# A change to a kernel

A Trainium2 kernel in raw Bass. Each change is traced through the code before it is run; then its result is given, and at the end why.

## The inputs

From the reference program:

~~~python
kernel_name = 'mk_sandwich_d4_jaxref_r8_18dee2'
~~~

The reference program's inputs, by name, type and shape:

~~~text
L0_attn_x: float32 [8, 256, 128]
L0_attn_qkv_w: float32 [128, 384]
L0_attn_qkv_b: float32 [384]
L0_attn_out_w: float32 [128, 128]
L0_attn_out_b: float32 [128]
L0_ffn_sg: float32 [352, 128]
L0_ffn_su: float32 [352, 128]
L0_ffn_sd: float32 [128, 352]
L0_ffn_rg: float32 [7, 352, 128]
L0_ffn_ru: float32 [7, 352, 128]
L0_ffn_rd: float32 [7, 128, 352]
L0_ffn_wr: float32 [7, 128]
L0_ffn_rb: float32 [7]
L1_attn_w_qkv: float32 [128, 384]
L1_attn_w_out: float32 [128, 128]
L1_attn_b_out: float32 [128]
L1_ffn_Wp1: float32 [128, 128]
L1_ffn_bp1: float32 [128]
L1_ffn_Wp2: float32 [128, 8]
L1_ffn_bp2: float32 [8]
L1_ffn_W1: float32 [8, 128, 256]
L1_ffn_b1: float32 [8, 256]
L1_ffn_W2: float32 [8, 256, 128]
L1_ffn_b2: float32 [8, 128]
L1_ffn_Wo: float32 [128, 128]
L1_ffn_bo: float32 [128]
L2_attn_Wq: float32 [128, 1024]
L2_attn_Wk: float32 [128, 256]
L2_attn_Wv: float32 [128, 256]
L2_attn_Wpost: float32 [1024, 128]
L2_ffn_Wp1: float32 [128, 128]
L2_ffn_bp1: float32 [128]
L2_ffn_Wp2: float32 [128, 8]
L2_ffn_bp2: float32 [8]
L2_ffn_W1: float32 [8, 128, 256]
L2_ffn_b1: float32 [8, 256]
L2_ffn_W2: float32 [8, 256, 128]
L2_ffn_b2: float32 [8, 128]
L2_ffn_Wo: float32 [128, 128]
L2_ffn_bo: float32 [128]
L3_attn_Wq: float32 [128, 128]
L3_attn_Wk: float32 [128, 128]
L3_attn_Wv: float32 [128, 128]
L3_attn_Wo: float32 [128, 128]
L3_ffn_centroid: float32 [8, 128]
L3_ffn_Wg: float32 [8, 128, 342]
L3_ffn_bg: float32 [8, 342]
L3_ffn_W1: float32 [8, 128, 342]
L3_ffn_b1: float32 [8, 342]
L3_ffn_W2: float32 [8, 342, 128]
L3_ffn_b2: float32 [8, 128]
~~~

## The kernel

This version passes the check below. Parts that the changes do not touch are left out, as marked.

~~~python
from contextlib import ExitStack
import math
import numpy as np
import concourse.bass as bass
from concourse import mybir
F32 = mybir.dt.float32
F32R = mybir.dt.float32r
U32 = mybir.dt.uint32
I32 = mybir.dt.int32
BF16 = mybir.dt.bfloat16
ALU = mybir.AluOpType
ACT = mybir.ActivationFunctionType
AX = mybir.AxisListType.X
P = 128
# ... lines 15 to 17 left out
TILES = SEQS * T
# ... lines 19 to 27 left out
NE = 8
F_EXP = {0: 352, 3: 342}
FC = 3
RT = 4
RUN = RT * P
RUNS = TILES // RT
DEPTH = 2
class Signal:
    def __init__(self, sem, per):
        self.sem, self.per = sem, per
    def credit(self, eng):
        eng.sem_inc(self.sem, DEPTH * self.per)
# ... lines 40 to 42 left out
def own_wait(eng, sem):
    eng.sem_inc(sem, 1)
# ... lines 45 to 65 left out
def issue(part):
    for _ in part:
        pass
# ... lines 69 to 102 left out
        self.ps = ctx.enter_context(nc.psum_tensor(f"{name}_banks", [P, 8, BANK], F32))
# ... lines 104 to 122 left out
class Norm:
    def __init__(self, st, name, n):
        self.n = n
        self.waited = st.dve_waited
        self.stats = st.sb(f"{name}_stats", [P, n, 6])
# ... lines 128 to 133 left out
    def moments(self, nc, dve, chain, src):
        for j in range(self.n):
            last = nc.vector.bn_stats(self.stats[:, j, :], src(j))
# ... lines 137 to 139 left out
        for j in range(self.n):
            last = nc.vector.bn_aggr(self.mean_var[:, j, :], self.stats[:, j, :])
# ... lines 142 to 152 left out
def add_normed(nc, dve, chain, norm, i, x, tile0, f):
    dve.wait_ge(norm.rstd_ready.sem, norm.rstd_ready.at(i, 1))
    for j in range(norm.n):
        last = norm.apply(nc, j, f[:, j, :], f[:, j, :])
    last.then_inc(chain.next(), 1)
    dve.wait_ge(chain.sem, chain.so_far())
    for j in range(norm.n):
        last = nc.vector.tensor_tensor(x[:, tile0 + j, :], x[:, tile0 + j, :], f[:, j, :], ALU.add)
# ... lines 161 to 169 left out
class Ahead:
    def __init__(self, nc, st, g, n):
        self.nc, self.st, self.g, self.n, self.a = nc, st, g, n, g.ahead
        self.stats_done, self.mv_done, self.var_ready, self.rstd_ready, self.y_done = (st.sem(f"ahead_{k}") for k in (
            "stats_done", "mv_done", "var_ready", "rstd_ready", "y_done"))
    def stats(self, dve, some):
        for t in some:
            self.nc.vector.bn_stats(self.a["stats"][:, t, :], self.g.x[:, t, :]).then_inc(self.stats_done, 1)
    def variance(self, dve):
        dve.wait_ge(self.stats_done, self.n)
        own_wait(dve, self.st.dve_waited)
        for t in range(self.n):
            last = self.nc.vector.bn_aggr(self.a["mv"][:, t, :], self.a["stats"][:, t, :])
# ... lines 183 to 207 left out
class Selected:
    def __init__(self, nc, st, g, key, done, y, yT, hT, rT, f, t, banks, turn_banks=2, nav_banks=2,
# ... lines 210 to 223 left out
        self.stats = {k: st.sb(f"s_{k}_stats", [P, SEQS, T, 6]) for k in ("in", "out")}
# ... lines 225 to 227 left out
        (self.bo_ready, self.in_var, self.in_rstd, self.y_ready, self.yb_ready, self.yT_ps,
# ... lines 229 to 247 left out
    def in_stats(self, dve, i):
        dve.wait_ge(self.done, i + 1)
        for j in range(T):
            last = self.nc.vector.bn_stats(self.stats["in"][:, i, j, :], self.x[:, i * T + j, :])
        last.then_inc(self.in_stats_done, 1)
    def in_variance(self, dve, k):
# ... lines 254 to 256 left out
        for i in of:
            for j in range(T):
                last = self.nc.vector.bn_aggr(self.mv["in"][:, i, j, :], self.stats["in"][:, i, j, :])
# ... lines 260 to 268 left out
    def normed(self, dve, i):
        k = [i in of for of in self.together].index(True)
        dve.wait_ge(self.in_rstd, k + 1)
# ... lines 272 to 292 left out
    def out_stats(self, dve, i):
        dve.wait_ge(self.f_ready, i + 1)
        for j in range(T):
            last = self.nc.vector.bn_stats(self.stats["out"][:, i, j, :], self.f[i % 4][:, j, :])
        last.then_inc(self.out_stats_done, 1)
    def out_moments(self, dve, i):
        dve.wait_ge(self.out_stats_done, i + 1)
        own_wait(dve, self.st.dve_waited)
        for j in range(T):
            last = self.nc.vector.bn_aggr(self.mv["out"][:, i, j, :], self.stats["out"][:, i, j, :])
# ... lines 303 to 314 left out
    def in_power(self, pool, k):
# ... lines 316 to 318 left out
        self.nc.gpsimd.tensor_tensor(self.rstd["in"][:, some, :], self.var["in"][:, some, :],
                                     self.g.minus_half[:, 0:len(of) * T].rearrange("p (i t) -> p i t", t=T),
                                     ALU.pow).then_inc(self.in_rstd, 1)
# ... lines 322 to 361 left out
    def turned(self, pe, i):
        pe.wait_ge(self.y_ready, i + 1)
        before = i + 1 - self.turn_banks if i < SEQS - 1 else i
        if before > 0:
            pe.wait_ge(self.yT_ready, before)
        for j in range(T):
            last = self.nc.tensor.transpose(self.turn_bank(i)[:, j * P:(j + 1) * P], self.y[i][:, j, :], self.g.ident[:, :])
# ... lines 369 to 409 left out
def attention8(nc, g, layer, key, prefetch=None, background=None, spare=None, ffn_key=None, experts_dram=None,
# ... lines 411 to 420 left out
    with ExitStack() as ctx:
        st = Stage(nc, ctx, f"a{layer}")
        ps = st.ps
# ... lines 424 to 428 left out
        y = [g.ahead["y"][:, k * T:(k + 1) * T, :] for k in range(2)]
# ... lines 430 to 445 left out
        stats = {k: st.sb(f"{k}_stats", [P, SEQS, T, 6]) for k in ("in", "out")}
# ... lines 447 to 451 left out
        (in_var, in_rstd, y_ready, yT_ps, yT_ready, qk_ps, cos_ready, rot_ps, rot_ready, qk_ready, hi_ready, lo_ready, v_ps,
         v_ready, stack_ps, stack_ready) = (st.sem(n) for n in (
             "in_var", "in_rstd", "y_ready", "yT_ps", "yT_ready", "qk_ps", "cos_ready", "rot_ps", "rot_ready", "qk_ready",
# ... lines 455 to 460 left out
        ahead = Ahead(nc, st, g, RT if causal else T)
# ... lines 462 to 521 left out
        def _(pool):
# ... lines 523 to 545 left out
            def step(s, u):
# ... lines 547 to 555 left out
                if u == DI + 2 and i0 == 0 and rope:
                    pool.sem_inc(in_rstd, 1)
                elif u == (1 if causal else DI + 2) and i0 in valid:
                    pool.wait_ge(in_var, i0 + 1)
                    nc.gpsimd.tensor_tensor(rstd["in"][:, i0, :], var["in"][:, i0, :], g.minus_half[:, 0:T],
                                            ALU.pow).then_inc(in_rstd, 1)
# ... lines 562 to 596 left out
            for s in range(SLOTS):
                for u in range(S):
# ... lines 599 to 601 left out
                    if causal and s == LASTS + 4 and u == MP:
                        ahead.power(pool)
            pool.wait_ge(x_done, SEQS)
            if ffn_key:
# ... lines 606 to 608 left out
                for i in range(1, SEQS):
                    ffn.out_power(pool, i)
                    ffn.residual(pool, i - 1)
                    if i == 5:
                        ahead.power(pool)
# ... lines 614 to 618 left out
        def _(dve):
            def operands():
# ... lines 621 to 623 left out
                if causal:
                    dve.wait_ge(g.loaded["first"], 32)
                    nc.vector.tensor_copy(masks[:, :, :], g.masks[:, 0:1, :])
                    nc.vector.tensor_copy(ident16[:, :], g.ident[:, :]).then_inc(masks_ready, 1)
            def row_stats(k, i, src):
                for j in range(T):
                    last = nc.vector.bn_stats(stats[k][:, i, j, :], src(j))
                last.then_inc(stats_ready[k], 1)
            def variance(k, i, done):
                dve.wait_ge(stats_ready[k], i + 1)
                own_wait(dve, st.dve_waited)
                for j in range(T):
                    last = nc.vector.bn_aggr(mv[k][:, i, j, :], stats[k][:, i, j, :])
# ... lines 637 to 662 left out
            def step(s, u):
# ... lines 664 to 711 left out
                if u == DY and i0 in valid and (causal or i0):
                    dve.wait_ge(in_rstd, i0 + 1)
# ... lines 714 to 782 left out
            if rope:
                dve.sem_inc(y_ready, 1)
                dve.sem_inc(stats_ready["in"], 1)
                dve.sem_inc(in_var, 1)
                operands()
            for s in range(SLOTS):
                for u in range(S):
# ... lines 790 to 792 left out
                    if causal and s == LASTS + 4 and u == MP:
                        dve.wait_ge(x_done, RT // T)
                        ahead.stats(dve, range(RT))
                        ahead.variance(dve)
            if causal:
                dve.wait_ge(ahead.var_ready, 1)
            if ffn_key:
# ... lines 800 to 806 left out
                for i in range(2, SEQS):
# ... lines 808 to 811 left out
                    if i == 5:
                        ahead.stats(dve, range(T))
                    if i == 6:
                        ahead.variance(dve)
                ffn.out_moments(dve, LASTS)
                ffn.added(dve, LASTS - 1)
                ahead.normed(dve)
                ffn.added(dve, LASTS)
                dve.wait_ge(ahead.y_done, 1)
# ... lines 821 to 955 left out
        def _(pe):
# ... lines 957 to 959 left out
            def busy(n, bank):
                for _ in range(n):
                    mm(ps[:, bank, 0:P], g.ident[:, :], g.ident[:, :], start=True, stop=True)
# ... lines 963 to 1069 left out
            def row_maxima(i, h):
                pe.wait_ge(rowmax_ready, S * i + (h + 1) * HS)
                j = 2 * pair(i, h)
                for t in range(T):
                    last = nc.tensor.transpose(ps[0:2 * NG, h, t * P:(t + 1) * P], rowmax[i % 2][:, t, HG * j:HG * j + 2 * HG],
                                               g.ident[:, :])
                last.then_inc(max_ps, 1)
            def step(s, u):
                ip, i1, i2, i3 = s - 1, s - 2, s - 3, s - 4
                scores(i1, i2, u)
                if u == 0 and ip in valid:
# ... lines 1081 to 1083 left out
                    for t in range(T):
                        last = nc.tensor.transpose(ps[:, 0, t * P:(t + 1) * P], y[ip % 2][:, t, :], g.ident[:, :])
# ... lines 1086 to 1145 left out
                if u == MO and i3 in valid:
# ... lines 1147 to 1149 left out
                    for t in range(T):
                        last = nc.tensor.transpose(ps[:, 7, t * P:(t + 1) * P], cx[:, t, :], g.ident[:, :])
# ... lines 1152 to 1250 left out
    if n < NE:
        w |= {"last_gu_hi": sb("last_gu_hi", [P, width]), "last_gu_lo": sb("last_gu_lo", [P, width]),
              "last_down": sb("last_down", [P, FC, 2, P]), "raw_gu": sb("raw_gu", [P, width], F32),
              "raw_down": sb("raw_down", [P, FC, P], F32)}
    else:
        w["last_row"] = sb("last_row", [P, n, width], F32)
    w["offset"], w["bytes"], w["gu_hi_bytes"] = offset, nc.sbuf_base - offset, 4 * n * width
    w["loaded"] = ctx.enter_context(nc.semaphore(f"e{layer}_loaded"))
    w["parts"] = (16 if n < NE else 32) + 16 * FC
    return w
def weight_parts(w, layer, e):
    if e is None or (type(e) is int and e == ROUTED[layer]):
        return w["last_gu_hi"][:, :], w["last_gu_lo"][:, :], w["last_down"][:, :, :, :]
    return w["gu_hi"][:, e, :], w["gu_lo"][:, e, :], w["down"][:, e, :, :, :]
def raw_parts(w, layer, e):
    r = ROWS_DOWN[layer] - 2 * P
    if e == ROUTED[layer]:
        return w["raw_gu"][:, :], w["raw_down"][:, 0:2, :], w["raw_down"][0:r, 2, :]
    return (w["gu_lo"][:, e, :].bitcast(F32), w["down"][:, e, 0:2, 1, :].bitcast(F32),
            w["down"][0:r, e, 2, 1, :].bitcast(F32))
MOE = {
    0: [("router", NE), ("logit_bias", NE), ("iota", NE)],
    3: [("router", NE), ("iota", NE)],
}
MIX = [("wqk", 2 * P), ("wv", P), ("wo", P), ("blocks", P)]
ROUTED = {0: NE - 1, 3: NE}
TOKENS = TILES * P
FIRST_SHARED = 10
ROW = P + 2
def blocks_of(layer):
    return (2 * TOKENS + ROUTED[layer] * (P - 1)) // P
def early_blocks(layer):
    return -((ROUTED[layer] * (P - 1) - TOKENS) // P)
def dispatch_rows(layer):
    return ROUTED[layer] * TOKENS + P
def fill_rows(eng, g, layer, part, parts, done):
    n = dispatch_rows(layer) // P
    a, b = n * part // parts, n * (part + 1) // parts
# ... lines 1289 to 1295 stand in the diff
              "slot", ("score", 2), ("norm", 3), "slot", ("gap", 2), ("one_hot", 2), "slot", ("spot", 2), ("share", 2),
              ("send", 2), ("router", 3), "slot", ("score", 3), "slot", ("gap", 3), ("one_hot", 3), "slot",
              ("spot", 3), ("share", 3), ("send", 3), "slot", ("map", 0)]
    slots = iter(range(-2, W + 2))
    return [("slot", next(slots)) if e == "slot" else e for e in events] + [("slot", s) for s in slots]
def mixed_events(W):
    less = {("c_stats", 0): [0], ("c_stats", 1): [1], ("c_norm", 1): [2], ("c_scores", 0): [3], ("c_stats", 2): [4],
            ("stats", 0): [5], ("norm", 1): [6], ("stats", 2): [7]}
    highs = {("c_norm", 0): [0, 1], ("c_zn", 0): [2, 3], ("norm", 0): [4, 5], ("norm", 1): [6], ("norm", 2): [7]}
    splits = {("c_norm", 1): [0, 1], ("c_shift", 0): [2, 3], ("c_shift", 1): [4], ("c_shift", 2): [5], ("norm", 2): [6],
              ("c_shift", 3): [7]}
    def with_weights(e):
        return ([e] + [("high", s) for s in highs.get(e, [])] + [("split", s) for s in splits.get(e, [])]
                + [("less_last", s) for s in less.get(e, [])])
    events = with_weights(("c_stats", 0)) + with_weights(("c_norm", 0))
    for k in range(RUNS + 3):
        a, b, c, d = k, k - 1, k - 2, k - 3
        step = [("c_shift", c), ("c_res", c), ("c_scores", b), ("c_proj", a), ("stats", c), ("send", d - 1, 3),
                ("one_hot", d), ("c_zn", b), ("gap", d), ("ranked", d), ("norm", c), ("routed", d), ("early", d),
                ("send", d, 0), ("c_stats", a + 1), ("c_out", b), ("send", d, 1), ("router", c), ("c_norm", a + 1),
                ("score", c), ("send", d, 2)]
        ranked = [("spot", d), ("share", d)]
        for e in step:
            if 0 <= e[1] < RUNS and e[0] in ("ranked", "routed"):
                events += ranked if (e[0] == "ranked") == (d == RUNS // 2) else []
            elif 0 <= e[1] < RUNS and (e[0] != "early" or d == RUNS // 2):
                events += with_weights(e)
    events += [("send", RUNS - 1, 3)]
    events.remove(("gap", RUNS - 1))
    at = events.index(("spot", RUNS - 1)) + 1
    events = events[:at] + [("slot", -2), ("slot", -1), ("gap", RUNS - 1)] + events[at:]
    return events + [("map", 0)] + [("slot", s) for s in range(W + 2)]
def experts(nc, g, layer, key, w, mix=None, out=None):
    width = F_EXP[layer]
    by_distance = layer == 3
    SCALE = float(D8) ** -0.5
    rows_of = [P, P, width - 2 * P]
    down_rows_of = [P, P, ROWS_DOWN[layer] - 2 * P]
# ... lines 1334 to 1340 left out
    with ExitStack() as ctx:
        st = Stage(nc, ctx, f"m{layer}")
        ps = st.ps
# ... lines 1344 to 1351 left out
        score = [st.sb(f"score{k}", [P, RT, NE]) for k in range(2)]
# ... lines 1353 to 1365 left out
        before = st.sb("before", [P, NE, NE])
# ... lines 1367 to 1385 left out
        stats = {k: st.sb(f"{k}_stats", [P, TILES, 6]) for k in kinds}
# ... lines 1387 to 1389 left out
        if by_distance:
# ... lines 1391 to 1399 left out
            cy, cyT = flat[3][:, 0:RUN], flat[3][:, RUN:2 * RUN]
# ... lines 1401 to 1405 left out
        (tables_ready, places_ready, region_ready, hi_ready, split_ready, in_var, in_rstd, y_ready, copied, yT_ps,
         yT_ready, router_ps, score_ready, top_ready, gap_ready, th_ready, share_ready, one_hot_ready, rank_ps, spot_ready,
         idx_ready, early_map, late_map) = (st.sem(n) for n in (
             "tables_ready", "places_ready", "region_ready", "hi_ready", "split_ready", "in_var",
             "in_rstd", "y_ready", "copied", "yT_ps", "yT_ready", "router_ps", "score_ready", "top_ready", "gap_ready",
# ... lines 1411 to 1419 left out
        ahead = Ahead(nc, st, g, T)
# ... lines 1421 to 1424 left out
        if by_distance:
            dist_ready, c2_ready, c2_ps, less_ready, stored = (st.sem(n) for n in (
                "dist_ready", "c2_ready", "c2_ps", "less_ready", "stored"))
            (c_in_var, c_in_rstd, c_y_ready, c_yT_ps, c_yT_ready, c_qk_ps, c_qk_ready, c_v_ps, c_v_ready, c_z_ps,
             c_top_ready, c_exp_ready, c_zn_ready, c_cx_ps, c_cx_ready, c_out_ps, c_out_var, c_out_rstd, c_shift_ready,
             c_f_ready, c_x_done) = (st.sem(n) for n in (
                 "c_in_var", "c_in_rstd", "c_y_ready", "c_yT_ps", "c_yT_ready", "c_qk_ps", "c_qk_ready", "c_v_ps",
# ... lines 1432 to 1442 left out
        W = len(work)
        first_early, first_late = work.index(("routed", 0)), work.index(("routed", EARLY))
        events = mixed_events(W) if by_distance else shared_first_events(W)
        events += [("combine", 0), ("combine", 1), ("shift", 0), ("combine", 2), ("shift", 1), ("combine", 3),
                   ("shift", 2), ("residual", 0), ("residual", 1), ("ahead", 0), ("shift", 3), ("ahead_power", 0),
# ... lines 1448 to 1495 left out
        def _(pool):
# ... lines 1497 to 1526 left out
                                             result[b % RB][:, :], None, bounds_check=2 * TOKENS - 1,
                                             oob_is_err=False).then_inc(result_sent[b % RB], 16)
                if b == NB - 1:
                    pool.drain()
            for kind, r, *t in events:
                if kind == "c_stats" and r == 0:
                    pool.sem_inc(c_in_rstd, 1)
                elif kind == "c_stats":
                    power("c_in", r, c_in_var, c_in_rstd)
                if kind == "c_out":
                    power("c_out", r, c_out_var, c_out_rstd)
                if kind == "stats" and r == 0 and not by_distance:
                    pool.sem_inc(in_rstd, 1)
                elif kind == "stats":
                    power("in", r, in_var, in_rstd)
                if kind == "ahead_power" and not by_distance:
                    ahead.power(pool)
                if kind == "score" and by_distance:
                    pool.wait_ge(top_ready, r + 1)
                    if r >= 2:
                        pool.wait_ge(gap_ready, r - 1)
                    nc.gpsimd.tensor_tensor(dist[r % 2][:, :, :], top[r % 2][:, :, 0:2],
                                            g.plus_half[:, 0:2 * RT].rearrange("p (t c) -> p t c", t=RT),
                                            ALU.pow).then_inc(dist_ready, 1)
                if kind == "send":
                    send(r, t if t else range(RT))
                if kind == "slot" and routed(r - 2) is not None:
                    send_result(r - 2)
                if kind == "combine":
                    if not by_distance:
                        pool.wait_ge(parts_loaded[r], 32)
                        a = parts[r]
                        nc.gpsimd.tensor_tensor(a[:, 0, :, :], a[:, 0, :, :], a[:, 1, :, :], ALU.add).then_inc(sum_ready, 1)
                if kind == "shift":
                    power("out", r, out_var, out_rstd)
            pool.wait_ge(x_done, RUNS + 1)
        @block.vector
        def _(dve):
# ... lines 1565 to 1570 stand in the diff
                dve.wait_ge(c2_ps, 1)
                nc.vector.tensor_copy(c2[:, NE:2 * NE], c2_sum).then_inc(c2_ready, 1)
                dve.wait_ge(c2_ready, 3)
            else:
                nc.vector.memset(ps[:, 5, 2 * P:3 * P], 0.0).then_inc(hidden_ones, 1)
            def tables():
                dve.wait_ge(tables_ready, 1)
                nc.vector.tensor_copy(limit_f[:, :], limit[:, :])
                nc.vector.tensor_copy(number_f[:, :], number[:, :])
                io = at["iota"]
                nc.vector.tensor_tensor(before[:, :, :], io.rearrange("p (e o) -> p e o", o=1).to_broadcast([P, NE, NE]),
                                        io.rearrange("p (o e) -> p o e", o=1).to_broadcast([P, NE, NE]), ALU.is_ge)
                for k in range(2):
                    last = nc.vector.tensor_copy(yrow[k][:, :, P:P + 1].rearrange("p t o -> p (t o)").bitcast(I32),
                                                 place[:, k, :])
                last.then_inc(places_ready, 1)
                if by_distance:
                    nc.vector.memset(yrow[1][:, :, P - 1:P], 1.0)
            def moments(k, r, src, done):
                for j in range(RT):
                    last = nc.vector.bn_stats(stats[k][:, r * RT + j, :], src(j))
                steps.after(last)
                steps.wait(dve)
                own_wait(dve, st.dve_waited)
                for j in range(RT):
                    last = nc.vector.bn_aggr(mv[k][:, r * RT + j, :], stats[k][:, r * RT + j, :])
                steps.after(last)
                steps.wait(dve)
                nc.vector.tensor_scalar(var[k][:, tiles(r)], mv[k][:, tiles(r), 1], EPS, None, ALU.add).then_inc(done, 1)
            def centred(k, j, r, o):
                t = r * RT + j
                m, s = (g.ahead["mv"], g.ahead["rstd"]) if r == 0 and not by_distance else (mv[k], rstd[k])
                return nc.vector.tensor_scalar(o, x[:, t, :], m[:, t, 0:1], s[:, t:t + 1], ALU.subtract, ALU.mult)
            def less_last(e):
                dve.wait_ge(w["loaded"], w["parts"])
                raw_gu, _, _ = raw_parts(w, layer, e)
                nc.vector.tensor_tensor(raw_gu, raw_gu, w["last_row"][:, e, :], ALU.subtract).then_inc(less_ready, 1)
            def split(e):
                r = down_rows_of[2]
                dve.wait_ge(hi_ready, e + 1)
                gu_hi, gu_lo, down = weights(e)
                raw_gu, raw_full, raw_rest = raw_parts(w, layer, e)
                nc.vector.tensor_tensor(gu_lo, raw_gu, gu_hi.bitcast(F32), ALU.subtract)
                nc.vector.tensor_tensor(down[:, 0:2, 1, :], raw_full, down[:, 0:2, 0, :].bitcast(F32), ALU.subtract)
                nc.vector.tensor_tensor(down[0:r, 2, 1, :], raw_rest, down[0:r, 2, 0, :].bitcast(F32),
                                        ALU.subtract).then_inc(split_ready, 1)
            def channel_norm(r):
                dve.wait_ge(c_in_rstd, r + 1)
                if r >= 1:
                    dve.wait_ge(c_yT_ps, r)
                for j in range(RT):
                    last = centred("c_in", j, r, cy[:, j * P:(j + 1) * P])
                last.then_inc(c_y_ready, 1)
            def channel_scores(r):
                dve.wait_ge(c_z_ps, r + 1)
                steps.after(nc.vector.tensor_tensor(
                    cz[:, :, :], ps[:, 4, 0:2 * P].rearrange("p (s q) -> p s q", s=2),
                    cat["blocks"].rearrange("p (o q) -> p o q", o=1).to_broadcast([P, 2, P]), ALU.add))
                steps.wait(dve)
                steps.after(nc.vector.reduce_max(ctop[:, :], cz[:, :, :], AX))
                steps.wait(dve)
                nc.vector.tensor_scalar(cneg[:, :], ctop[:, :], -SCALE, None, ALU.mult).then_inc(c_top_ready, 1)
            def channel_weights(r):
                dve.wait_ge(c_exp_ready, r + 1)
                steps.after(nc.vector.reciprocal(crecip[:, :], ctotal[:, :]))
                steps.wait(dve)
                if r >= 1:
                    dve.wait_ge(c_cx_ps, r)
                for s in range(2):
                    last = nc.vector.tensor_scalar(czn[:, s, :], cz_exp[:, s, :], crecip[:, s:s + 1], None, ALU.mult)
                last.then_inc(c_zn_ready, 1)
            def shifts(k, r, o, ready, done):
                dve.wait_ge(ready, r + 1)
# ... lines 1644 to 1650 stand in the diff
            def scores(r):
                k = r % 2
                if r >= 2:
                    dve.wait_ge(dist_ready if by_distance else gap_ready, r - 1)
                if by_distance:
                    steps.after(nc.vector.tensor_tensor(sq_y[:, tiles(r)], mv["in"][:, tiles(r), 1], rstd["in"][:, tiles(r)],
                                                        ALU.mult))
                    steps.wait(dve)
                    steps.after(nc.vector.tensor_tensor(sq_y[:, tiles(r)], sq_y[:, tiles(r)], rstd["in"][:, tiles(r)],
                                                        ALU.mult))
                dve.wait_ge(router_ps, r + 1)
                if by_distance:
                    nc.vector.memset(yrow[0][:, tiles(r), P - 1:P], 1.0)
                logit_bias = c2[:, NE:2 * NE] if by_distance else at["logit_bias"]
                bc = logit_bias.rearrange("p (o e) -> p o e", o=1).to_broadcast([P, RT, NE])
                nc.vector.tensor_tensor(score[k][:, :, :], logits.rearrange("p (t e) -> p t e", t=RT),
                                        bc, ALU.add).then_inc(logits_read, 1)
                dve.wait_ge(logits_read, r + 1)
                if by_distance:
                    steps.after(nc.vector.scalar_tensor_tensor(
                        score[k][:, :, :], sq_y[:, tiles(r)].rearrange("p (t o) -> p t o", o=1).to_broadcast([P, RT, NE]),
                        float(P), score[k][:, :, :], ALU.mult, ALU.add))
                    steps.wait(dve)
                    steps.after(nc.vector.tensor_scalar(score[k][:, :, :], score[k][:, :, :], 1e-12, None, ALU.max))
                    steps.wait(dve)
                own_wait(dve, st.dve_waited)
                for t in range(RT):
                    last = nc.vector.max(top[k][:, t, :], score[k][:, t, :])
                last.then_inc(score_ready, 1)
                dve.wait_ge(score_ready, r + 1)
                own_wait(dve, st.dve_waited)
                for t in range(RT):
                    last = nc.vector.max_index(top_at[k][:, t, :], top[k][:, t, :], score[k][:, t, :])
                last.then_inc(top_ready, 1)
                dve.wait_ge(top_ready, r + 1)
                steps.after(nc.vector.tensor_copy(top_atf[k][:, :, :], top_at[k][:, :, 0:2]))
            def gaps(r):
# ... lines 1688 to 1805 left out
                dve.wait_ge(second_ready, i + 1)
                if by_distance:
                    if b >= RB:
                        dve.wait_ge(result_sent[b % RB], 16 * (b // RB))
                    nc.vector.scalar_tensor_tensor(result[b % RB][:, :], o[:, 0:P], yb[b % YB][:, P + 1:P + 2],
                                                   second[i % 2][:, :], ALU.mult, ALU.add).then_inc(result_ready, 1)
                else:
                    nc.vector.tensor_tensor(result[b % RB][:, :], o[:, 0:P], result[b % RB][:, :], ALU.add).then_inc(
                        result_ready, 1)
            def combine(r):
                a = parts[r]
                if by_distance:
                    dve.wait_ge(parts_loaded[r], 32)
                    nc.vector.tensor_tensor(a[:, 0, :, :], a[:, 0, :, :], a[:, 1, :, :], ALU.add).then_inc(f_ready, 1)
                else:
                    dve.wait_ge(sum_ready, r + 1)
                    if r == 0:
                        dve.wait_ge(result_ready, W)
                    nc.vector.tensor_tensor(a[:, 0, :, :], a[:, 0, :, :], shared[:, tiles(r), :], ALU.add).then_inc(f_ready, 1)
                dve.wait_ge(f_ready, r + 1)
                moments("out", r, lambda j: a[:, 0, j, :], out_var)
            def centred_last():
                a = parts[RUNS - 1]
                for j in range(RT // 2, RT):
                    t = (RUNS - 1) * RT + j
                    last = nc.vector.tensor_scalar(a[:, 1, j, :], a[:, 0, j, :], mv["out"][:, t, 0:1], rstd["out"][:, t:t + 1],
                                                   ALU.subtract, ALU.mult)
                last.then_inc(half_normed, 1)
            def added(r, ready, n, j0, j1):
                dve.wait_ge(ready, n)
                some = slice(r * RT + j0, r * RT + j1)
                nc.vector.tensor_tensor(x[:, some, :], x[:, some, :], parts[r][:, 1, j0:j1, :], ALU.add).then_inc(x_done, 1)
            def residual(r):
                if r < RUNS - 1:
                    added(r, fn_ready, r + 1, 0, RT)
                else:
                    added(r, half_normed, 1, RT // 2, RT)
# ... lines 1843 to 1853 stand in the diff
                    dve.wait_ge(x_done, 1)
                    ahead.stats(dve, range(T))
                    ahead.variance(dve)
                if kind == "ahead_normed" and not by_distance:
                    ahead.normed(dve)
                if kind == "c_scores":
                    channel_scores(r)
                if kind == "c_zn":
                    channel_weights(r)
                if kind == "c_out":
                    dve.wait_ge(c_out_ps, r + 1)
                    if r == RUNS - 1:
                        nc.vector.memset(ps[:, 5, 2 * P:3 * P], 1.0).then_inc(hidden_ones, 1)
                    moments("c_out", r, lambda j: ps[:, 6, j * P:(j + 1) * P], c_out_var)
                if kind == "c_shift":
                    shifts("c_out", r, cshift, c_out_rstd, c_shift_ready)
                if kind == "c_res":
                    dve.wait_ge(c_f_ready, r + 1)
                    nc.vector.tensor_tensor(x[:, tiles(r), :], x[:, tiles(r), :],
                                            cf[:, :].rearrange("p (t d) -> p t d", t=RT), ALU.add).then_inc(c_x_done, 1)
                    dve.wait_ge(c_x_done, r + 1)
                if kind == "stats" and r == 0 and not by_distance:
                    dve.sem_inc(in_var, 1)
                elif kind == "stats":
                    moments("in", r, lambda j: x[:, r * RT + j, :], in_var)
                if kind == "norm":
                    norm(r)
                if kind == "score":
                    scores(r)
                if kind == "one_hot":
                    choices(r)
                if kind == "gap":
                    gaps(r)
                if kind == "spot":
                    spots(r)
                if kind == "share":
                    share(r)
# ... lines 1891 to 1898 left out
                if kind == "slot":
# ... lines 1900 to 1915 left out
                if (kind, r) == ("c_norm", 0) or (not by_distance and n == 7):
                    tables()
            dve.wait_ge(x_done, RUNS + 1)
            if not by_distance:
                dve.wait_ge(ahead.y_done, 1)
        @block.scalar
        def _(act):
# ... lines 1923 to 1968 left out
            for kind, r, *_ in events:
                if kind == "c_norm":
                    act.wait_ge(c_yT_ps, r + 1)
                    if r >= 1:
                        act.wait_ge(c_v_ps, r)
                    nc.scalar.activation(cyT[:, :], ps[:, 0, :], ACT.Copy).then_inc(c_yT_ready, 1)
# ... lines 1975 to 2000 left out
                if kind == "norm":
                    act.wait_ge(yT_ps, r + 1)
                    if r >= 2:
                        act.wait_ge(router_ps, r - 1)
                    nc.scalar.activation(yT[r % 2][:, :], ps[:, 7, :], ACT.Copy).then_inc(yT_ready, 1)
                    act.wait_ge(y_ready, r + 1)
                    n = P - 1 if by_distance else P
                    nc.scalar.activation(yrow[1][:, tiles(r), 0:n], yrow[0][:, tiles(r), 0:n], ACT.Copy).then_inc(copied, 1)
                if kind == "gap":
                    act.wait_ge(gap_ready, r + 1)
                    if r >= 2:
                        act.wait_ge(share_ready, r - 1)
                    if by_distance:
                        nc.scalar.activation(th[r % 2][:, :], gap[r % 2][:, :], ACT.Exp).then_inc(th_ready, 1)
                    else:
                        nc.scalar.activation(th[r % 2][:, :], gap[r % 2][:, :], ACT.Tanh, scale=0.5).then_inc(th_ready, 1)
                if kind == "high":
                    high(r)
                if kind == "gap" and r == RUNS - 1 and by_distance:
                    nc.scalar.preload_act_table(ACT.Silu)
                if kind == "slot":
                    if there(r):
                        gates(r)
                    if there(r + 2):
                        high_y(r + 2)
                    if there(r - 1):
                        high_hT(r - 1)
                    if there(r - 2):
                        results(r - 2)
                if kind == "combine" and r == 0:
                    load_parts(act, 1)
                    if not by_distance:
                        nc.scalar.preload_act_table(ACT.Exp)
                if kind == "shift":
                    normed(r, shift_ready, fn_ready, lambda j: parts[r][:, 1, j, :], lambda j: parts[r][:, 0, j, :], "out", shift,
                           RT // 2 if r == RUNS - 1 else RT)
        @block.tensor
        def _(pe):
            mm = nc.tensor.matmul
# ... lines 2040 to 2045 stand in the diff
            if not by_distance:
                for _ in range(4):
                    mm(ps[:, 7, 0:P], g.ident[:, :], g.ident[:, :], start=True, stop=True)
            pe.wait_ge(tables_ready, 2)
            router = c2[:, 2 * NE:3 * NE] if by_distance else at["router"]
            def keep_busy(n, b):
                for _ in range(n):
                    mm(ps[:, b, 0:P], g.ident[:, :], g.ident[:, :], start=True, stop=True)
            def channel_projections(r):
                pe.wait_ge(c_yT_ready, r + 1)
                if r >= 1:
                    pe.wait_ge(c_qk_ready, r)
                for j in range(RT):
                    last = mm(ps[:, 2 + j // 2, (j % 2) * 2 * P:(j % 2 + 1) * 2 * P], cyT[:, j * P:(j + 1) * P], cat["wqk"],
                              start=True, stop=True)
                last.then_inc(c_qk_ps, 1)
                if r >= 1:
                    pe.wait_ge(c_v_ready, r)
                mm(ps[:, 1, :], cat["wv"], cyT[:, :], start=True, stop=True).then_inc(c_v_ps, 1)
            def channel_scores(r):
                if r == RUNS - 1:
                    keep_busy(11, 0)
                pe.wait_ge(c_qk_ready, r + 1)
                if r >= 1:
                    pe.wait_ge(c_top_ready, r)
                if r >= 2:
                    pe.wait_ge(score_ready, r - 1)
                qk = cqk[r % 2]
                for s in range(2):
                    for t in range(T):
                        j = s * T + t
                        last = mm(ps[:, 4, s * P:(s + 1) * P], qk[:, j, P:2 * P], qk[:, j, 0:P], start=t == 0, stop=t == T - 1)
                last.then_inc(c_z_ps, 1)
            def channel_values(r):
                if r == RUNS - 1:
                    keep_busy(24, 0)
                if r >= 1:
                    pe.wait_ge(c_cx_ready, r)
                keep_busy((0, 4, 4, 0)[r], 5)
# ... lines 2085 to 2096 left out
            def ranks(r):
                if by_distance and r >= RUNS - 2:
                    keep_busy((24, 16)[r - RUNS + 2], 0)
                if by_distance and r + 2 < RUNS:
                    pe.wait_ge(c_top_ready, r + 3)
                if not by_distance and r + 1 < RUNS:
                    pe.wait_ge(yT_ready, r + 2)
                    pe.wait_ge(logits_read, r + 1)
                    if r == 0:
                        keep_busy(6, 7)
# ... lines 2107 to 2120 left out
            def turn(i):
# ... lines 2122 to 2130 left out
                nc.tensor.transpose(ps[:, 4, 0:P], src, g.ident[:, :]).then_inc(t_ps, 1)
# ... lines 2132 to 2136 left out
                    o = ps[:, 2 * (i % 2) + k, 0:width]
                    s = slice(k * width, (k + 1) * width)
                    mm(o, y_hi[i % 3][:, :], gu_hi[:, s], start=True, stop=False)
                    mm(o, y_hi[i % 3][:, :], gu_lo[:, s], start=False, stop=False)
                    last = mm(o, y_lo[i % 3][:, :], gu_hi[:, s], start=False, stop=True)
                last.then_inc(gu_ps, 1)
            def turn_h(i):
                pe.wait_ge(h_ready, i + 1)
                if i >= 1:
                    pe.wait_ge(hT_lo_ready, i)
                else:
                    pe.wait_ge(hidden_ones, 1)
                for c in range(FC):
                    r = rows_of[c]
                    last = nc.tensor.transpose(ps[0:r, 5, c * P:(c + 1) * P], h[i % 2][:, c * P:c * P + r], g.ident[:, :])
                last.then_inc(hT_ps, 1)
            def down(i, e):
                if i == W - 1:
                    pe.wait_ge(hT_lo_ready, i + 1)
                behind = 2 if i >= by_turns else 1
                if i >= behind:
                    pe.wait_ge(result_ready, i - behind + 1)
                o = ps[:, out_bank(i), 0:2 * P]
                both = o.rearrange("p (k d) -> p k d", k=2)
                _, _, part = weights(e)
                for c in range(FC):
                    r = down_rows_of[c]
                    mm(both, hT_hi[i % 2][0:r, c, :], part[0:r, c, :, :], start=c == 0, stop=False)
                    last = mm(o[:, 0:P], hT_lo[i % 2][0:r, c, :], part[0:r, c, 0, :], start=False,
                              stop=c == FC - 1)
                last.then_inc(down_ps, 1)
            expert = {}
            def expert_of(i):
                if routed(i) is None:
                    return None
                if i not in expert:
                    expert[i] = pe.value_load(map_entry(work[i][1], 0), min_val=0, max_val=E - 1)
# ... lines 2174 to 2187 stand in the diff
                if kind == "c_scores":
                    channel_scores(r)
                if kind == "c_zn":
                    channel_values(r)
                if kind == "c_out":
                    channel_output(r)
                if kind == "norm":
                    if not by_distance:
                        keep_busy((0, 3, 7, 3)[r], next_gate)
                    if r >= 1:
                        pe.wait_ge(yT_ready, r)
                    if not by_distance:
                        if r >= 1:
                            pe.wait_ge(logits_read, r)
                            keep_busy((7, 8, 10)[r - 1], 7)
                    else:
                        keep_busy((0, 0, 7, 12)[r], 7)
                    pe.wait_ge(y_ready, r + 1)
                    for j in range(RT):
                        last = nc.tensor.transpose(ps[:, 7, j * P:(j + 1) * P], yrow[0][:, r * RT + j, 0:P], g.ident[:, :])
                    last.then_inc(yT_ps, 1)
                if kind == "router":
                    if not by_distance:
                        keep_busy((2, 0, 3, 3)[r], next_gate)
                    pe.wait_ge(yT_ready, r + 1)
                    if by_distance and r + 1 < RUNS:
                        pe.wait_ge(c_top_ready, r + 2)
                    if r >= 1:
                        pe.wait_ge(rank_read, r)
                    for j in range(RT):
                        last = mm(logits[:, j * NE:(j + 1) * NE], yT[r % 2][:, j * P:(j + 1) * P], router, start=True,
                                  stop=True)
                    last.then_inc(router_ps, 1)
                if kind == "spot":
                    ranks(r)
                if kind == "slot":
                    if r == -2 and by_distance:
                        keep_busy(4, 0)
# ... lines 2226 to 2246 left out
            if not by_distance:
                pe.wait_ge(out_rstd, RUNS - 1)
                for _ in range(14):
                    mm(ps[:, 0, 0:P], g.ident[:, :], g.ident[:, :], start=True, stop=True)
GQA = [("wq", NH * D64), ("wk", NG * P), ("wv", NG * D64), ("wpost", NH * D64)]
def grouped_attention_ffn(nc, g, key, head_rows_dram, w, last_loads, ffn_key, experts_dram):
# ... lines 2253 to 2257 left out
    with ExitStack() as ctx:
        st = Stage(nc, ctx, "a2")
        ps = st.ps
        at = columns(g.w[key], GQA)
        y = [st.sb(f"y{k}", [P, T, P]) if k else g.ahead["y"][:, 0:T, :] for k in range(6)]
        ahead = Ahead(nc, st, g, RT)
# ... lines 2264 to 2289 left out
        stats = {k: st.sb(f"{k}_stats", [P, SEQS, T, 6]) for k in ("in", "out")}
# ... lines 2291 to 2294 left out
        (in_var, in_rstd, y_ready, yT_ps, yT_ready, q_ps, q_hi, q_lo, k_ps, k_hi, k_lo, v_ps, v_ready) = (
            st.sem(n) for n in ("in_var", "in_rstd", "y_ready", "yT_ps", "yT_ready", "q_ps", "q_hi", "q_lo", "k_ps", "k_hi",
# ... lines 2297 to 2374 left out
        def _(pool):
            def in_power(i):
                pool.wait_ge(in_var, i + 1)
                nc.gpsimd.tensor_tensor(rstd["in"][:, i, :], var["in"][:, i, :], g.minus_half[:, 0:T],
                                        ALU.pow).then_inc(in_rstd, 1)
# ... lines 2380 to 2389 left out
            def prologue():
                pool.sem_inc(in_rstd, 1)
# ... lines 2392 to 2449 left out
            for i in range(1, SEQS):
                ffn.out_power(pool, i)
                ffn.residual(pool, i - 1)
                if i == 5:
                    ahead.power(pool)
# ... lines 2455 to 2457 left out
        def _(dve):
            def moments(k, i, src, done):
                for j in range(T):
                    last = nc.vector.bn_stats(stats[k][:, i, j, :], src(j))
# ... lines 2462 to 2464 left out
                for j in range(T):
                    last = nc.vector.bn_aggr(mv[k][:, i, j, :], stats[k][:, i, j, :])
# ... lines 2467 to 2555 left out
            def in_normed(i):
                dve.wait_ge(in_rstd, i + 1)
# ... lines 2558 to 2563 left out
            def prologue():
                dve.sem_inc(y_ready, 1)
                dve.sem_inc(in_var, 1)
# ... lines 2567 to 2643 left out
            for i in range(2, SEQS):
# ... lines 2645 to 2648 left out
                if i in (4, 5):
                    dve.wait_ge(ffn.x_done, i - 3)
                    ahead.stats(dve, range((i - 4) * T, (i - 3) * T))
                if i == 6:
                    ahead.variance(dve)
            ffn.out_moments(dve, LAST)
            ffn.added(dve, LAST - 1)
            ahead.normed(dve)
            ffn.added(dve, LAST)
            dve.wait_ge(ahead.y_done, 1)
# ... lines 2659 to 2795 left out
        def _(pe):
            mm = nc.tensor.matmul
            pe.wait_ge(loaded, 16)
            def busy(n, bank):
                for _ in range(n):
                    mm(ps[:, bank, 0:P], g.ident[:, :], g.ident[:, :], start=True, stop=True)
# ... lines 2802 to 2876 left out
            def row_maxima(i, j):
                pe.wait_ge(rowmax_ready, S * i + 2 * j + 2)
                for t in range(T):
                    last = nc.tensor.transpose(ps[0:HG, 0, t * P:(t + 1) * P],
                                               rowmax[i % 2][:, t, j, :, :].rearrange("p h n -> p (h n)"), g.ident[:, :])
# ... lines 2882 to 2894 left out
            def turn(i):
                for t in range(T):
                    last = nc.tensor.transpose(ps[:, 0, SEQ + t * P:SEQ + (t + 1) * P], y[i % 6][:, t, :], g.ident[:, :])
# ... lines 2898 to 3092 left out
class Globals:
    pass
def program(nc, a, out_dram):
    g = Globals()
    with ExitStack() as ctx:
# ... lines 3098 to 3100 left out
        g.ident = sb("ident", [P, P])
# ... lines 3102 to 3104 left out
        g.ahead = {k: sb(f"ahead_{k}", [P, RT] + shape) for k, shape in (
            ("stats", [6]), ("mv", [2]), ("var", []), ("rstd", []), ("y", [P]))}
# ... lines 3107 to 3145 left out
        def load_rest(sp):
            sp.dma_start(g.ident[:, :], a["ident"]).then_inc(g.loaded["first"], 16)
# ... lines 3148 to 3174 left out
def packed(inputs):
# ... lines 3176 to 3178 left out
    a = {"x": f32("L0_attn_x"), "ident": np.eye(P, dtype=np.float32)}
# ... lines 3180 to 3256 left out
~~~

## The check

Each version is built for the chip and then run in the instruction-level simulator with its race detector on. The run must end, and the outputs must be finite and agree with the reference within bounds. A version can fail by a data race, a semaphore race, a deadlock, NaN or inf, wrong values, a read of memory that it has not written, or a refusal by the build. The simulator fills memory that was never written with NaN and refuses most reads of bytes that still belong to an earlier tile.

## Change 1, to the kernel above

~~~diff
--- before.py
+++ after.py
@@ -1289,7 +1289,7 @@
     eng.dma_start(g.rows[layer][a:b, :, :].rearrange("n p c -> p n c"),
                   g.fill[:, :].rearrange("p (o c) -> p o c", o=1).to_broadcast([P, b - a, ROW])).then_inc(done, 16)
 def shared_first_events(W):
-    events = [("stats", 0), ("stats", 1), ("norm", 0), ("stats", 2), ("router", 0), "slot", ("score", 0), ("norm", 1),
+    events = [("stats", 0), ("norm", 0), ("stats", 1), ("stats", 2), ("router", 0), "slot", ("score", 0), ("norm", 1),
               "slot", ("gap", 0), ("one_hot", 0), ("spot", 0), ("share", 0), ("send", 0, 0), ("send", 0, 1),
               ("send", 0, 2), "slot", ("router", 1), ("stats", 3), ("send", 0, 3), ("score", 1), ("norm", 2), "slot",
               ("gap", 1), ("one_hot", 1), "slot", ("spot", 1), ("share", 1), ("send", 1), ("router", 2), ("early", 0),
@@ -1565,6 +1565,8 @@
             dve.wait_ge(loaded, 16)
             nc.vector.tensor_scalar(region[:, :], at["iota"], float(TOKENS), None, ALU.mult).then_inc(region_ready, 1)
             if by_distance:
+                dve.sem_inc(c_in_var, 1)
+                dve.sem_inc(c_y_ready, 1)
                 nc.vector.memset(ones_f[:, :], 1.0)
                 nc.vector.tensor_tensor(c2[:, 0:NE], at["router"], at["router"], ALU.mult).then_inc(c2_ready, 1)
                 nc.vector.tensor_scalar(c2[:, 2 * NE:3 * NE], at["router"], -2.0, None, ALU.mult).then_inc(c2_ready, 1)
@@ -1644,7 +1646,8 @@
                 nc.vector.scalar_tensor_tensor(o[:, tiles(r)], mv[k][:, tiles(r), 0], -1.0, rstd[k][:, tiles(r)],
                                                ALU.mult, ALU.mult).then_inc(done, 1)
             def norm(r):
-                dve.wait_ge(in_rstd, r + 1)
+                if r or by_distance:
+                    dve.wait_ge(in_rstd, r + 1)
                 for j in range(RT):
                     last = centred("in", j, r, yrow[0][:, r * RT + j, 0:P])
                 last.then_inc(y_ready, 1)
@@ -1843,11 +1846,11 @@
                     added(r, fn_ready, r + 1, 0, RT // 2)
             for n, (kind, r, *_) in enumerate(events):
                 if kind == "c_stats" and r == 0:
-                    dve.sem_inc(c_in_var, 1)
+                    continue
                 elif kind == "c_stats":
                     moments("c_in", r, lambda j: x[:, r * RT + j, :], c_in_var)
                 if kind == "c_norm" and r == 0:
-                    dve.sem_inc(c_y_ready, 1)
+                    continue
                 elif kind == "c_norm":
                     channel_norm(r)
                 if kind == "ahead" and not by_distance:
@@ -2040,6 +2043,9 @@
             pe.wait_ge(loaded, 16)
             if by_distance:
                 pe.wait_ge(g.loaded[mix], 16)
+                for j in range(RT):
+                    last = nc.tensor.transpose(ps[:, 0, j * P:(j + 1) * P], g.ahead["y"][:, j, :], g.ident[:, :])
+                last.then_inc(c_yT_ps, 1)
                 pe.wait_ge(c2_ready, 2)
                 mm(c2_sum, ones_f[:, :], c2[:, 0:NE], start=True, stop=True).then_inc(c2_ps, 1)
                 pe.wait_ge(c2_ready, 3)
@@ -2174,14 +2180,12 @@
                 return expert[i]
             next_gate = 0
             for kind, r, *_ in events:
-                if kind == "c_norm":
-                    if r >= 1:
-                        pe.wait_ge(c_yT_ready, r)
-                    keep_busy((2, 0, 8, 6)[r], 0)
+                if kind == "c_norm" and r >= 1:
+                    pe.wait_ge(c_yT_ready, r)
+                    keep_busy((0, 0, 8, 6)[r], 0)
                     pe.wait_ge(c_y_ready, r + 1)
                     for j in range(RT):
-                        last = nc.tensor.transpose(ps[:, 0, j * P:(j + 1) * P],
-                                                   cy[:, j * P:(j + 1) * P] if r else g.ahead["y"][:, j, :], g.ident[:, :])
+                        last = nc.tensor.transpose(ps[:, 0, j * P:(j + 1) * P], cy[:, j * P:(j + 1) * P], g.ident[:, :])
                     last.then_inc(c_yT_ps, 1)
                 if kind == "c_proj":
                     channel_projections(r)
~~~

### Trace

1. The diff, hunk by hunk.
- `shared_first_events`: `("norm", 0)` moves ahead of `("stats", 1)`, for the layer without `by_distance`.
- DVE prologue, `by_distance`: adds `sem_inc(c_in_var, 1)` and `sem_inc(c_y_ready, 1)`.
- `norm(r)`: the wait on `in_rstd` is dropped for r = 0 when not `by_distance`.
- DVE event loop: `("c_stats", 0)` and `("c_norm", 0)` now execute `continue` in place of their `sem_inc`.
- PE prologue, `by_distance`: four transposes of `g.ahead["y"]` into PSUM bank 0, with `c_yT_ps` incremented.
- PE loop: `c_norm` acts only for r >= 1, and the keep_busy count for r = 0 goes from 2 to 0.

2. Event order in layer 0. The new indices are 0 stats 0, 1 norm 0, 2 stats 1, 3 stats 2, 4 router 0, 5 slot, 6 score 0, 7 norm 1. The length is unchanged, so `n == 7` still calls `tables()` after norm 1. On PE, ACT and Pool, norm 0 is gated by `y_ready >= 1` and `yT_ps >= 1`. DVE performs norm 0 and increments `y_ready` before it goes to `moments("in", 1, ...)`. Nothing in norm 0 needs stats 1, so no cycle appears.

3. Does norm 0 in layer 0 lose a needed wait? `centred("in", j, 0, ...)` selects `g.ahead["mv"]` and `g.ahead["rstd"]` when `r == 0 and not by_distance`. These were filled in the previous stage. There `ahead.normed(dve)` ran and `dve.wait_ge(ahead.y_done, 1)` followed. The wait on `in_rstd >= 1` was met by Pool's bare `pool.sem_inc(in_rstd, 1)`, which carried no data. Norm 1 still waits for `in_rstd >= 2`: one bare increment plus one from `power("in", 1, ...)`. Removing the first wait takes away no data order.

4. The two new DVE increments in layer 3. `c_in_var` reaches 1 in the prologue, then `moments("c_in", 1, ...)` brings it to 2. Pool handles c_stats 0 with `sem_inc(c_in_rstd, 1)`, and its `power` for r = 1 uses `c_in_var`. `c_y_ready` reaches 1 in the prologue, then `channel_norm(1)` makes it 2, and PE waits for `r + 1 = 2`. Both semaphores have DVE as their only incrementing engine in the printed lines, and each total matches the old one. These counts close.

5. The moved transposes. The destination is `ps[:, 0, 0:512]`, which is 4 x 128 fp32 = 2048 bytes, one bank. The operands are `g.ahead["y"][:, j, :]` for j = 0..3 and `g.ident`. The former wait `c_y_ready >= 1` was met by a bare `sem_inc` and protected no write in this stage. The bytes of y come from grouped attention, whose DVE block ends on `ahead.y_done`. The increment of `c_yT_ps` gives 1, which ACT meets with `wait_ge(c_yT_ps, 1)` before it copies bank 0. PE for r = 1 waits for `c_yT_ready >= 1` before it touches bank 0. The deleted busy matmuls for r = 0 computed nothing used. The definition of `c2_sum` is left out, so whether its bank meets ACT's early read of bank 0 cannot be decided from the printed lines.

6. The DVE loop with `continue`. The body no longer falls through for two events. For `("c_stats", 0)` the remaining tests are on other kinds, so none of the printed ones would have fired. For `("c_norm", 0)` the same holds for the middle of the body, but its last lines are:
`if (kind, r) == ("c_norm", 0) or (not by_distance and n == 7):` followed by `tables()`.
Question: can that call still be reached in layer 3? For event `("c_norm", 0)` the `continue` goes to the next event before this line. For every other event the first half is false. With `by_distance` true the second half is false. Hence `tables()` is never traced for layer 3.

7. What goes with `tables()`. Its lines write `limit_f`, `number_f`, `before`, the index column `yrow[k][:, :, P:P + 1]` for both k, and `yrow[1][:, :, P - 1:P] = 1.0`. It also makes the only printed increment of `places_ready`: `last.then_inc(places_ready, 1)`. No printed line elsewhere in layer 3 replaces any of these. Layer 3's own `st.sem("places_ready")` therefore stays at 0. The tensors belong to this stage's allocations, so layer 0's call does not supply them.

8. Who depends on them? ROW is P + 2, so a dispatched row carries the place column as well as the 128 features. Pool's `send` body is left out, and so is the wait on `places_ready`. The name and the shape of the work put that wait at the consumer of the place column, the sends. The first such event in `mixed_events` comes at k = 3, d = 0: one_hot 0, gap 0, then spot 0 and share 0 (the `routed` position, as 0 != RUNS // 2 = 2), then `("send", 0, 0)`. A wait for 1 on a semaphore at 0 would stop Pool there.

9. Consequence of a stopped Pool. The next Pool event after `("send", 0, 0)` that others need is c_out 2, which is `power("c_out", 2, ...)`. `c_out_rstd` stays at 2, so DVE's `shifts("c_out", 2, ...)` at k = 4 waits for 3 for ever. PE and ACT then starve behind DVE. Every engine ends up waiting.

10. Could an unwritten read come earlier? `before`, `limit_f` and `number_f` hold expert-order comparisons and limits, natural inputs to the block map and to the `early` event. `early` is placed only at d = 2 (k = 5), and `map` later still; DVE would already be stopped at k = 4. If spot 0 or share 0 used one of them, an unwritten read would come first, but those bodies are left out. `yrow[1]` column P - 1 and column P are read by the sends, behind the presumed wait. ACT copies only columns 0 to P - 2 of `yrow[0]`, and PE transposes only 0:P, with P - 1 of `yrow[0]` handled elsewhere.

11. Weighing. The loss of `tables()` in layer 3 is certain on every schedule, and a pass is very unlikely. The most probable first symptom is a wait on `places_ready` that no increment can meet, hence a hang. A read of unwritten `before`, `limit_f` or the `yrow` columns is the second candidate. A bank 0 conflict with `c2_sum` is only a remote possibility.

Verdict before the run: it deadlocks (chance of passing: 3 in 100).

### Result

The version deadlocked.

~~~text
DeadlockException: Deadlock detected!
simulate(): machine quiescent with 14 timeline(s) still parked — deadlock:
  Core 0: PL is stuck at I-17261 (EventSemaphore, just before kernel.py:1519): m3_places_ready (Sem122) is 0 and must be >= 1. Nothing found on this core adds to it under that name.
  Core 0: SP is stuck at I-16627 (EventSemaphore, just before kernel.py:1483): m3_rows_sent0 (Sem170) is 0 and must be >= 256. PL I-17264 (DMACopy, kernel.py:1519) would add 16, but comes 2 instructions after I-17261,
~~~

## Trying a fix

Steps 6 and 7 found it: PL's wait for `m3_places_ready` >= 1 stays at 0 without `tables()`. SP's `m3_rows_sent0`, 0 of 256, waits behind PL's DMACopy I-17264; the message is cut there. The repair lets `("c_norm", 0)` reach the loop's last lines.

~~~diff
--- before.py
+++ after.py
@@ -1850,7 +1850,5 @@
                 elif kind == "c_stats":
                     moments("c_in", r, lambda j: x[:, r * RT + j, :], c_in_var)
-                if kind == "c_norm" and r == 0:
-                    continue
-                elif kind == "c_norm":
+                if kind == "c_norm" and r >= 1:
                     channel_norm(r)
                 if kind == "ahead" and not by_distance:
~~~

Event `("c_norm", 0)` falls through to `tables()`, whose increment brings `places_ready` to 1; run 0's increment of `c_y_ready` stays in the prologue, so run 1 still finds 2. The `continue` for `c_stats` skips no printed work. A conflict of the early bank 0 transposes with `c2_sum` could still show, but the deadlocked run went past that point without a report, so it weighs little. Chance of passing: 90 in 100.

The patched version passed the check.

The pass confirms the cause: once `("c_norm", 0)` falls through, `tables()` is issued and the waits are met. It does not prove each hunk of the change alone, and the patched version was not run on a chip. The patch cures the fault; only the `continue` on `c_norm` is taken back. Which bank `c2_sum` uses stays a guess at left-out lines.

## Why change 1 failed

A wait for at least 1 on a semaphore that stays at 0 cannot be met; that rule comes from the code and the message. Before the change, the branch for `("c_norm", 0)` only ran `dve.sem_inc(c_y_ready, 1)` and fell through, which kept `tables()` in the program. The Trainium skill's page on debugging hangs lists unsatisfiable semaphore waits as a cause, so a chip would hang too (not run).

The trace in hindsight. The forecast before the first run was right; step 6 decided it, and step 7 found the lost increment. Step 3 is likely false in "There `ahead.normed(dve)` ran and `dve.wait_ge(ahead.y_done, 1)` followed": norm 0 reads RT tiles of mean and rstd, and in the attention stage `Ahead(nc, st, g, RT if causal else T)` gives RT only when causal. The printed causal lines there issue `ahead.stats`, `ahead.variance`, a wait on `ahead.var_ready` and Pool's `ahead.power`; `ahead.normed` is printed there only under `if ffn_key:`. Its conclusion that the dropped wait met a bare increment stands. Step 2 is wrong to name Pool: Pool's printed event loop has no branch for `norm`, so beside DVE PE and ACT take part; that no cycle appears is unaffected. Step 8 guessed the wait in the left-out `send` body, and the message confirms it. Step 9's chain through `c_out_rstd` recounts correctly, but the message excerpt names only PL and SP. Step 5's doubt about `c2_sum` and bank 0 also applies to the patched version, where the check raised nothing.

To carry over. When a loop branch gains a `continue`, read to the end of the loop body for later statements that the same event would still have reached, and list the writes and increments that are lost with them.
